# Second-layer attention masks on the vector engine: edge-bit extraction moved to its own double buffer and issued one chunk ahead

A Trainium2 kernel in raw Bass, reviewed for correctness before it was run.

## The reference

~~~python
import numpy as np
import jax
import jax.numpy as jnp
def _softmax(x, axis=-1):
    return jax.nn.softmax(x, axis=axis)
def _gelu(x):
    return jax.nn.gelu(x, approximate=True)
def _silu(x):
    return jax.nn.silu(x)
def _sigmoid(x):
    return jax.nn.sigmoid(x)
def _layernorm(x, axis=-1, eps=1e-05):
    m = jnp.mean(x, axis=axis, keepdims=True)
    v = jnp.var(x, axis=axis, keepdims=True)
    return (x - m) / jnp.sqrt(v + eps)
def _scatter_add(tgt, idx, src, axis=0):
    return tgt.at[idx].add(src)
def _segment_sum(src, seg, n):
    return jax.ops.segment_sum(src, seg, n)
kernel_name = 'mk_adj_resnorm_d2_adj_r2_7cbf16'
def setup_inputs(seed: int=0):
    np.random.seed(seed)
    _w = jnp.asarray
    def _rec_inputs():
        import jax
        import jax.numpy as jnp
        _gk = jax.random.key(seed)
        x = -0.0005207 + 1.001 * jax.random.normal(jax.random.fold_in(_gk, 1), (8192, 128), jnp.float32)
        _a = jax.random.bernoulli(jax.random.fold_in(_gk, 2), 0.000976562, (8192, 8192))
        _a = jnp.logical_or(_a, jnp.swapaxes(_a, -1, -2))
        _a = jnp.logical_or(_a, jnp.eye(8192, dtype=bool))
        adj = _a.astype(jnp.int32)
        return (x, adj)
    x, adj = _rec_inputs()
    def _L0_gnn_setup():
        import jax, jax.numpy as jnp
        import numpy as np
        N = 4096
        IN_F = 128
        OUT_F = 128
        key = jax.random.key(seed)
        k_v, k_adj, k1, k2, k3, kb = jax.random.split(key, 6)
        stdv = 1.0 / np.sqrt(OUT_F)
        V = jax.random.normal(k_v, (N, IN_F), dtype=jnp.float32)
        adj = jax.random.randint(k_adj, (N, N), 0, 4, dtype=jnp.int32)
        w1 = jax.random.uniform(k1, (IN_F, OUT_F), jnp.float32, -stdv, stdv)
        w2 = jax.random.uniform(k2, (IN_F, OUT_F), jnp.float32, -stdv, stdv)
        w3 = jax.random.uniform(k3, (IN_F, OUT_F), jnp.float32, -stdv, stdv)
        bias = jax.random.uniform(kb, (OUT_F,), jnp.float32, -stdv, stdv)
        return {'V': V, 'adj': adj, 'w1': w1, 'w2': w2, 'w3': w3, 'bias': bias}
    _L0_gnn_all = _L0_gnn_setup()
    _L0_gnn_in = {k: v for k, v in _L0_gnn_all.items() if k in ('w1', 'w2', 'w3', 'bias')}
    del _L0_gnn_all
    def _L1_gnn_setup():
        import jax, jax.numpy as jnp
        import numpy as np
        NEG_INF = -9000000000000000.0
        LEAKY_SLOPE = 0.01
        key = jax.random.key(seed)
        ks = jax.random.split(key, 8)
        N, D = (4096, 128)
        X = jax.random.normal(ks[0], (N, D), dtype=jnp.float32)
        adj = jax.random.randint(ks[1], (N, N), 0, 2, dtype=jnp.int32)
        W = jax.random.normal(ks[2], (D, D), dtype=jnp.float32) * (1.0 / np.sqrt(D))
        b = jax.random.normal(ks[3], (D,), dtype=jnp.float32) * 0.01
        we1 = jax.random.normal(ks[4], (D, 1), dtype=jnp.float32) * (1.0 / np.sqrt(D))
        be1 = jax.random.normal(ks[5], (1,), dtype=jnp.float32) * 0.01
        we2 = jax.random.normal(ks[6], (D, 1), dtype=jnp.float32) * (1.0 / np.sqrt(D))
        be2 = jax.random.normal(ks[7], (1,), dtype=jnp.float32) * 0.01
        return {'X': X, 'adj': adj, 'W': W, 'b': b, 'we1': we1, 'be1': be1, 'we2': we2, 'be2': be2}
    _L1_gnn_all = _L1_gnn_setup()
    _L1_gnn_in = {k: v for k, v in _L1_gnn_all.items() if k in ('W', 'b', 'we1', 'be1', 'we2', 'be2')}
    del _L1_gnn_all
    return {'x': x, 'adj': adj, 'L0_gnn_w1': _L0_gnn_in['w1'], 'L0_gnn_w2': _L0_gnn_in['w2'], 'L0_gnn_w3': _L0_gnn_in['w3'], 'L0_gnn_bias': _L0_gnn_in['bias'], 'L1_gnn_W': _L1_gnn_in['W'], 'L1_gnn_b': _L1_gnn_in['b'], 'L1_gnn_we1': _L1_gnn_in['we1'], 'L1_gnn_be1': _L1_gnn_in['be1'], 'L1_gnn_we2': _L1_gnn_in['we2'], 'L1_gnn_be2': _L1_gnn_in['be2']}
def reference(x, adj, L0_gnn_w1, L0_gnn_w2, L0_gnn_w3, L0_gnn_bias, L1_gnn_W, L1_gnn_b, L1_gnn_we1, L1_gnn_be1, L1_gnn_we2, L1_gnn_be2):
    import jax
    import jax.numpy as jnp
    def _L0_gnn_ref(V, adj, w1, w2, w3, bias):
        import jax, jax.numpy as jnp
        import numpy as np
        N = 4096
        IN_F = 128
        OUT_F = 128
        o1 = jnp.matmul((adj == 1).astype(jnp.float32), jnp.matmul(V, w1))
        o2 = jnp.matmul((adj == 2).astype(jnp.float32), jnp.matmul(V, w2))
        o3 = jnp.matmul((adj == 3).astype(jnp.float32), jnp.matmul(V, w3))
        return o1 + o2 + o3 + bias
    def _L1_gnn_ref(X, adj, W, b, we1, be1, we2, be2):
        import jax, jax.numpy as jnp
        import numpy as np
        NEG_INF = -9000000000000000.0
        LEAKY_SLOPE = 0.01
        h = X @ W.T + b
        e1 = h @ we1 + be1
        e2 = h @ we2 + be2
        e = e1 + e2.T
        e = jnp.where(e >= 0, e, LEAKY_SLOPE * e)
        scores = jnp.where(adj > 0, e, NEG_INF)
        attention = jax.nn.softmax(scores, axis=1)
        return attention @ h
    x = _layernorm(x + _L0_gnn_ref(x, adj, L0_gnn_w1, L0_gnn_w2, L0_gnn_w3, L0_gnn_bias), axis=-1)
    x = _layernorm(x + _L1_gnn_ref(x, adj, L1_gnn_W, L1_gnn_b, L1_gnn_we1, L1_gnn_be1, L1_gnn_we2, L1_gnn_be2), axis=-1)
    return x
_drawn_inputs = setup_inputs
def setup_inputs(seed=0):
    import zlib
    import numpy as np
    out = dict(_drawn_inputs(seed))
    spreads = {}
    factors = {'L1_gnn_b': 6.752}
    for name, (base, spread) in spreads.items():
        noise = np.random.default_rng([zlib.crc32(name.encode()), seed]).standard_normal(out[name].shape)
        drawn = base * np.exp(spread * noise) if base else spread * noise
        out[name] = jnp.asarray(drawn.astype(out[name].dtype))
    for name, factor in factors.items():
        out[name] = (out[name] * factor).astype(out[name].dtype)
    return out
~~~

## The kernel before

This version passed the check below.

Parts that the change does not touch are left out, as marked.

~~~python
from contextlib import ExitStack
import concourse.bass as bass
from concourse import mybir
F32, BF16, F16 = mybir.dt.float32, mybir.dt.bfloat16, mybir.dt.float16
U16, I32 = mybir.dt.uint16, mybir.dt.int32
ALU = mybir.AluOpType
ACT = mybir.ActivationFunctionType
AX = mybir.AxisListType.X
ds = bass.ds
P = 128
D = 128
GT = 4
GR = GT * P
CB = 4
CC = CB * P
NBUF = 4
LO = 2048.0
BSC = 1024.0
SLOPE = 0.01
EPS = 1e-5
STEEP = 1e20
TB = D + 1
SPAN = 16.0
H_MAX = 60.0
NO_EDGE = -9e15
VB = 2 * CB
def build(nc, x, adj, w1, w2, w3, bias, W, b, we1, be1, we2, be2, out):
    N = x.shape[0]
    G = N // GR
    JB = N // P
    NC = N // CC
    NP = 2 * NC
    NQ = 2 * JB // VB
    W_ALL = 16 * 11
    PAIRS = NC // 2
    with ExitStack() as ctx:
        def sb(name, shape, dt):
            return ctx.enter_context(nc.sbuf_tensor(name, shape, dt))
        def sem(name):
            return ctx.enter_context(nc.semaphore(name))
        x1_dram = nc.dram_tensor("x1_scratch", (N, D), F32).ap()
        e1_dram = nc.dram_tensor("e1_scratch", (G, P, GT), F32).ap()
        e2_dram = nc.dram_tensor("e2_scratch", (JB, P), F32).ap()
        edges = sb("edges", [P, JB, GR], U16)
        h_sb = sb("h_sb", [P, JB, D], F32)
        x_in = h_sb
        tab = sb("tab", [P, 2, JB, 2 * TB], F16)
        tab_flat = tab[:, :, :, :].rearrange("p a j c -> p (a j c)")
        o_v, o_a = 0, JB * 2 * D
        o_t = o_a + NBUF * GT * CC
        o_m = o_t + 4 * 2 * GR
        assert o_m + GT * CC <= 2 * JB * 2 * TB or N < 8192
        if N < 8192:
            tab_flat = sb("pass_area", [P, o_m + GT * CC], F16)[:, :]
        v_hl = tab_flat[:, o_v:o_a].rearrange("p (j c) -> p j c", c=2 * D)
        adj_sb = tab_flat[:, o_a:o_t].bitcast(BF16).rearrange("p (n t c) -> p n t c", n=NBUF, t=GT)
        adjT = tab_flat[:, o_t:o_m].bitcast(BF16).rearrange("p (n c) -> p n c", n=4)
        largest = tab_flat[:, o_m:o_m + GT * CC].bitcast(BF16)
        work = sb("work", [P, 6 * CC * CB // 2], F32)
        masks = work[:, :].bitcast(BF16).rearrange("p (k n c) -> p k n c", k=3, n=2)
        gate, pos, neg = masks[:, 0], masks[:, 1], masks[:, 2]
        epi = [work[:, GR * n:GR * (n + 1)].rearrange("p (t c) -> p t c", t=GT) for n in range(6)]
        xg, y_tmp, yT_sb, v_sb, x1_sb, x1T_sb = epi[:6]
        stage = sb("stage", [P, 2, VB, D], F32)
        e1_row = sb("e1_row", [P, 2, GR], F32)
        hf = h_sb[:, :, :].rearrange("p j c -> p (j c)")
        if N < 8192:
            hf = sb("epi1", [P, 5 * GT * TB + 3 * GR], F32)[:, :]
        o_n = 4 * GT * TB
        o_x = o_n + GT * TB
        pos_part, neg_part = [hf[:, n * GT * 2 * TB:(n + 1) * GT * 2 * TB]
                              .rearrange("p (t c) -> p t c", t=GT) for n in range(2)]
        num_den = hf[:, o_n:o_n + GT * TB].rearrange("p (t c) -> p t c", t=GT)
        x1_in, v2, out_sb = [hf[:, o_x + GR * n:o_x + GR * (n + 1)].rearrange("p (t c) -> p t c", t=GT)
                             for n in range(3)]
        tab_f32 = tab[:, :, :, :].rearrange("p a j c -> p (a j c)").bitcast(F32)
        score, e2_row = tab_f32[:, 0:N], tab_f32[:, N:2 * N]
        adj_row = edges[:, :, :].rearrange("p j r -> p (j r)").bitcast(BF16)[:, 0:N]
        prob_T = work[:, 0:CC].rearrange("p (t c) -> p t c", t=CB)
        x1_tile, v_tile, out_tile = [work[:, CC + n * D:CC + (n + 1) * D] for n in range(3)]
        e2_T = work[0:JB, CC + 3 * D:CC + 3 * D + P]
        tile_col = work[:, CC + 4 * D:CC + 4 * D + 8]
        w_sb = [sb(f"w{n}_sb", [P, D], F32)[:, :] for n in (1, 2, 3)]
        W_sb, WT, idf, onesq, hsum = [sb(n, [P, D], F32)[:, :] for n in ("W_sb", "WT", "idf", "onesq", "hsum")]
        idb = sb("idb", [P, P], BF16)
        biases = sb("biases", [P, 2 * D + 2], F32)
        c12 = sb("c12", [P, 2], F32)
        b_sq = sb("b_sq", [P, P], F32)
        b_col = sb("b_col", [P, 1], F32)
        we = sb("we", [P, 2], F32)
        u12 = sb("u12", [P, 2], F32)
        pow2 = sb("pow2", [P, 3, 16], F32)
        scale = sb("scale", [P, 1], F32)
        bits = sb("bits", [P, 16], U16)
        stats = sb("stats", [P, GT, 6], F32)
        mv = sb("mv", [P, GT, 2], F32)
        var = sb("var", [P, GT], F32)
        sd = sb("sd", [P, GT], F32)
        rs = sb("rs", [P, GT], F32)
        zr = sb("zr", [P, GT], F32)
        dn = sb("dn", [P, GT], F32)
        rd = sb("rd", [P, GT], F32)
        e12 = sb("e12", [P, 2, JB], F32)
        cols = sb("cols", [P, 10, JB], F32)
        (e2s, tt, lt, mx, ta, tc, a_row, c_row, bb, dd) = [cols[:, n, :] for n in range(10)]
        top = sb("top", [P, 4], F32)
        tops = sb("tops", [P, 4], F32)
        flag = sb("flag", [P, 2], I32)
        wide = sb("wide", [P, 4], F32)
        ne = sb("ne", [P, 2], F32)
        ps = ctx.enter_context(nc.psum_tensor("ps", [P, 8, GR], F32))
        E0, E1 = ps[:, 6, :], ps[:, 7, :]
        E0t, E1t = [e.rearrange("p (t c) -> p t c", t=GT) for e in (E0, E1)]
        y_high, y_low = ps[:, 4, :], ps[:, 5, :]
        y_high_t, y_low_t = [y.rearrange("p (t c) -> p t c", t=GT) for y in (y_high, y_low)]
        h_all = ps[:, 7, 3 * P:4 * P]
        factor = (mx, tt)
        def turned(n):
            return ps[:, 2 * n:2 * n + 2, :]
        def sems(*names):
            return [sem(n) for n in names]
        s_x, s_w, s_ident, s_const = sems("x_in", "weights_in", "identities", "constants")
        s_bsq, s_setup, s_setc = sems("b_spread", "setup_products", "setup_copied")
        s_vh, s_vr, s_vl = sems("x_high", "x_rest", "x_low")
        s_adj = [sem(f"adj_in_{n}") for n in range(NBUF)]
        s_turn, s_evac, s_mul, s_chk, s_pack = sems("adj_turned", "adjT_ready", "multiplied", "checked", "packed")
        names = ("y_half", "y_ready", "o_ready", "xg_in", "v_ready", "stats_ready",
                 "mean_ready", "var_ready", "sd_ready", "rs_ready", "x1_ready", "x1_turned", "x1T_ready",
                 "h_ready", "xb_ready", "e_ready", "e_copied", "x1_stored", "e1_stored", "scale_ready")
        fast = {name: sem(name) for name in names}
        general = {name: sem("general_" + name) for name in names}
        g_in, g_mask, g_turn, g_evac, g_mul, g_pack, g_zero = sems(
            "general_adj_in", "general_masked", "general_turned", "general_adjT_ready",
# ... lines 134 to 142 left out
        s_row = [sem(f"e1_row_in_{n}") for n in range(2)]
        s_gate, s_bit, s_pos, s_neg, s_used = sems(
            "gates_ready", "edge_bits_ready", "pos_ready", "neg_ready", "masks_used")
        s_acc, s_ppart, s_npart, s_add, s_x1in, s_v2, s_var2, s_sd2, s_out, s_stored = sems(
            "sums_done", "pos_parts_ready", "neg_parts_ready", "parts_added", "x1_in",
            "v2_ready", "var2_ready", "sd2_ready", "out_ready", "out_stored")
        s_num, s_zr, s_dn, s_rd, s_st2, s_mv2, s_rs2 = sems(
            "numerators_ready", "empty_rows", "denominators_ready", "reciprocals_ready", "stats2_ready",
            "mean2_ready", "rs2_ready")
        def ge(eng, s, value):
            if not (isinstance(value, int) and value <= 0):
                eng.wait_ge(s, value)
        def some(eng, lo, hi, body):
# ... lines 156 to 172 left out
        def pe_o(e, S, n, w, first_product):
            e.wait_ge(S["y_ready"], n + 1)
            if not first_product:
                e.wait_ge(S["v_ready"], n)
            for t in range(GT):
                last = e.matmul(E1t[:, t, :], yT_sb[:, t, :], w[:, :], start=True, stop=True)
            last.then_inc(S["o_ready"], 1)
        def sp_xg(e, S, g):
            e.dma_start(xg, x[ds(g * GR, GR), :].rearrange("(t p) f -> p t f", p=P)).then_inc(S["xg_in"], 16)
        def pool_xb(e, S, g):
            e.wait_ge(S["xg_in"], 16 * (g + 1))
            e.tensor_tensor(xg, xg, biases[:, 0:D].unsqueeze(1).broadcast_to([P, GT, D]), ALU.add)\
                .then_inc(S["xb_ready"], 1)
        def dve_v(e, S, n, g, first_product, last_product):
            e.wait_ge(S["o_ready"], n + 1)
            if first_product:
                e.wait_ge(S["xb_ready"], g + 1)
            else:
                e.wait_ge(S["v_ready"], n)
            e.tensor_tensor(v_sb, E1t, xg if first_product else v_sb, ALU.add).then_inc(S["v_ready"], 1)
            if last_product:
                e.wait_ge(S["v_ready"], n + 1)
# ... lines 195 to 207 left out
        def dve_x1(e, S, g):
# ... lines 209 to 211 left out
            for t in range(GT):
                last = e.tensor_scalar(x1_sb[:, t, :], v_sb[:, t, :], mv[:, t, 0:1], rs[:, t:t + 1],
                                       ALU.subtract, ALU.mult)
            last.then_inc(S["x1_ready"], 1)
        def sp_x1(e, S, g):
            e.wait_ge(S["x1_ready"], g + 1)
            e.dma_start(x1_dram[ds(g * GR, GR), :].rearrange("(t p) f -> p t f", p=P), x1_sb)\
                .then_inc(S["x1_stored"], 16)
            e.wait_ge(S["x1_stored"], 16 * (g + 1))
# ... lines 221 to 255 left out
        def multiply(e, slot, j, first, final):
            for jj in range(2):
                for k, y in enumerate((y_high, y_low)):
                    last = e.matmul(y, v_hl[:, ds(j + jj, 1), k * D:(k + 1) * D].rearrange("p a c -> p (a c)"),
                                    adjT[:, slot, jj * GR:(jj + 1) * GR],
                                    start=first and jj == 0, stop=final and jj == 1)
            return last
        def sums_done(e, g, t):
            if t < GT - 1:
                e.wait_ge(s_acc, (GT - 1) * g + t + 1)
            else:
                e.wait_ge(s_used, NC * (g + 1))
        MASKS = [(ALU.is_equal, 1.0, w_sb[0]), (ALU.is_equal, 2.0, w_sb[1]), (ALU.is_equal, 3.0, w_sb[2]),
                 (ALU.is_gt, 0.0, None)]
        NM = len(MASKS)
        blk = ctx.enter_context(nc.Block())
        @blk.sync
        def _(e):
            xt = x.rearrange("(j p) f -> p j f", p=P)
            for v in range(JB // VB):
                ge(e, s_x, 16 * v)
                if v > 1:
                    e.wait_ge(s_adj[(v - 1) % NBUF], 16 * ((v - 1) // NBUF + 1))
# ... lines 279 to 303 left out
            def row_of(g, turn):
                ge(e, s_gate, NC * (g - 1))
                e.dma_start(e1_row[:, turn, :], e1_dram[ds(g, 1)].rearrange("a p t -> a (p t)").broadcast_to([P, GR]))\
                    .then_inc(s_row[turn], 16)
            def x1_of(g):
                e.dma_start(x1_in, x1_dram[ds(g * GR, GR), :].rearrange("(t p) f -> p t f", p=P))\
                    .then_inc(s_x1in, 16)
            def store(g):
                e.wait_ge(s_out, g + 1)
                e.dma_start(out[ds(g * GR, GR), :].rearrange("(t p) f -> p t f", p=P), out_sb)\
                    .then_inc(s_stored, 16)
            row_of(0, 0)
# ... lines 316 to 330 left out
            with e.If(e.value_load(flag[0:1, 1:2], min_val=0, max_val=1) < 1):
# ... lines 332 to 334 left out
                def turn_of1(g, turn, last=False):
                    if not last:
                        row_of(g + 1, 1 - turn)
                    store(g - 1)
# ... lines 339 to 344 left out
        def _(e):
            def load(k, g, c):
                ge(e, s_turn, 2 * (k - NBUF + 1))
                ge(e, s_chk, k - NBUF + 2)
                e.dma_start(adj_sb[:, c % NBUF], adj[ds(g * GR, GR), c * CC:(c + 1) * CC]
                            .rearrange("(t p) c -> p t c", p=P)).then_inc(s_adj[c % NBUF], 16)
            for c in range(NBUF):
# ... lines 352 to 373 left out
            with e.If(e.value_load(flag[0:1, 0:1], min_val=0, max_val=1) > 0):
                with e.Fori(0, G) as g:
                    pool_xb(e, general, g)
                    for m in range(NM):
                        with e.Fori(0, NC) as c:
                            e.wait_ge(g_turn, 2 * ((g * NM + m) * NC + c) + 2)
                            e.dma_start(adj_sb[:, 0], adj[ds(g * GR, GR), ds(c * CC, CC)]
                                        .rearrange("(t p) c -> p t c", p=P)).then_inc(g_in, 16)
                all_tops(2)
# ... lines 383 to 387 left out
            with e.If(e.value_load(flag[0:1, 1:2], min_val=0, max_val=1) < 1):
                def full(q):
                    v, k = divmod(q, 2)
                    sl = slice(v * VB, (v + 1) * VB)
                    ge(e, s_low, q - 1)
                    e.tensor_tensor(stage[:, k], h_sb[:, sl, :],
                                    factor[k][:, sl].unsqueeze(2).broadcast_to([P, VB, D]),
# ... lines 395 to 405 left out
        def _(e):
# ... lines 407 to 415 left out
            def split_rest(v):
                e.wait_ge(s_vh, v + 1)
                sl = slice(v * VB, (v + 1) * VB)
                e.tensor_tensor(x_in[:, sl, :], x_in[:, sl, :], v_hl[:, sl, 0:D], ALU.subtract).then_inc(s_vr, 1)
            def pack(g, c):
                e.wait_ge(s_evac, 2 * (g * NC + c) + 2)
                dst = edges[:, CB * c:CB * (c + 1), :].rearrange("p j r -> p (j r)")
                two = 2 * (c % 2)
                src = adjT[:, two:two + 2, :].rearrange("p n c -> p (n c)")
                if isinstance(g, int) and g == 0:
                    e.tensor_copy(dst, src).then_inc(s_pack, 1)
                else:
                    e.wait_ge(s_pack, (g - 1) * NC + c + 1)
                    e.tensor_tensor(dst, dst, src, ALU.add).then_inc(s_pack, 1)
            def group(g):
                first = isinstance(g, int)
                for c in range(NC):
# ... lines 433 to 438 left out
                    if first and c % 2 == 0 and c < NC - 2:
                        split_rest(c // 2 + 1)
                    if not first:
                        if c == spot(5):
                            dve_v(e, fast, g - 1, g - 1, True, True)
# ... lines 444 to 491 left out
            with e.If(e.value_load(flag[0:1, 0:1], min_val=0, max_val=1) > 0):
# ... lines 493 to 495 left out
                with e.Fori(0, G) as g:
                    for m, (compare, value, w) in enumerate(MASKS):
                        with e.Fori(0, NC) as c:
# ... lines 499 to 502 left out
                            if w is None:
                                e.wait_ge(g_evac, 2 * (k + 1) + 2)
                                dst = edges[:, ds(c * CB, CB), :].rearrange("p j r -> p (j r)")
                                e.tensor_tensor(dst, dst, adjT[:, 0:2, :].rearrange("p n c -> p (n c)"),
                                                ALU.add).then_inc(g_pack, 1)
                        if w is not None:
                            n = g * (NM - 1) + m
                            e.wait_ge(g_mul, (n + 1) * NC)
# ... lines 511 to 530 left out
            with e.If(e.value_load(flag[0:1, 1:2], min_val=0, max_val=1) > 0):
# ... lines 532 to 535 left out
                with e.Fori(0, JB) as i:
# ... lines 537 to 545 left out
                    e.reduce_max(m, score, AX).then_inc(wd["max"], 1)
                    e.wait_ge(wd["max"], i + 1)
                    e.tensor_scalar(nm, m, -1.0, None, ALU.mult).then_inc(wd["max_negated"], 1)
                    e.wait_ge(wd["exp"], i + 1)
                    e.reduce_sum(den, score, AX).then_inc(wd["sum"], 1)
                    e.wait_ge(wd["sum"], i + 1)
                    e.reciprocal(rden, den).then_inc(wd["scale"], 1)
                    e.wait_ge(wd["scale"], 2 * i + 1)
                    e.wait_ge(wd["x1_in"], 16 * (i + 1))
                    e.wait_ge(wd["product"], NC * (i + 1))
                    e.scalar_tensor_tensor(v_tile, E1[:, 0:D], rden, x1_tile, ALU.mult, ALU.add).then_inc(wd["v"], 1)
                    e.wait_ge(wd["v"], i + 1)
                    e.bn_stats(stats[:, 0, :], v_tile).then_inc(wd["stats"], 1)
                    e.wait_ge(wd["stats"], i + 1)
                    e.memset(w_var, 0.0)
                    e.bn_aggr(mv[:, 0, :], stats[:, 0, :]).then_inc(wd["mean"], 1)
                    e.wait_ge(wd["mean"], i + 1)
                    e.tensor_scalar(w_var, mv[:, 0, 1:2], EPS, None, ALU.add).then_inc(wd["var"], 1)
                    e.wait_ge(wd["sd"], i + 1)
                    e.reciprocal(w_rs, w_sd).then_inc(wd["scale"], 1)
                    e.wait_ge(wd["scale"], 2 * i + 2)
                    e.tensor_scalar(out_tile, v_tile, mv[:, 0, 0:1], w_rs, ALU.subtract, ALU.mult)\
                        .then_inc(wd["out"], 1)
                    e.wait_ge(wd["stored"], 16 * (i + 2))
            with e.If(e.value_load(flag[0:1, 1:2], min_val=0, max_val=1) < 1):
                e.tensor_scalar(ne[:, 0:1], tops[:, 1:2], -1.0, None, ALU.mult)
                e.tensor_scalar(ne[:, 1:2], tops[:, 1:2], -SLOPE, None, ALU.mult).then_inc(s_exps, 1)
                e.tensor_scalar(e2s, e2, STEEP, None, ALU.mult).then_inc(s_exps, 1)
                link(e.tensor_scalar(tt, e1, tops[:, 1:2], None, ALU.add))
                link(e.tensor_scalar(lt, tt, SLOPE, None, ALU.mult))
                link(e.tensor_tensor(mx, tt, lt, ALU.max))
                e.tensor_tensor(ta, tt, mx, ALU.subtract)
                e.tensor_tensor(tc, lt, mx, ALU.subtract).then_inc(s_exps, 1)
                e.wait_ge(s_exps, 3)
                for k, (f, full_scale) in enumerate(((bb, BSC * LO), (dd, LO))):
                    e.wait_ge(s_exp, k + 1)
                    e.tensor_scalar(factor[k], f, full_scale, None, ALU.mult).then_inc(s_factor, 1)
                for k in range(2):
                    e.wait_ge(s_factor, k + 1)
                    one = tab[:, k, :, D]
                    link(e.tensor_scalar(one, factor[k], 1.0 / LO, None, ALU.mult))
                    e.scalar_tensor_tensor(tab[:, k, :, TB + D], one, -LO, factor[k], ALU.mult, ALU.add)
                e.wait_ge(s_exp, 3)
                e.tensor_scalar(a_row, a_row, 1.0 / BSC, None, ALU.mult).then_inc(s_factor, 1)
                def low(q):
                    v, k = divmod(q, 2)
                    sl = slice(v * VB, (v + 1) * VB)
                    e.wait_ge(s_high, q + 1)
                    e.scalar_tensor_tensor(tab[:, k, sl, TB:TB + D], tab[:, k, sl, 0:D], -LO, stage[:, k],
                                           ALU.mult, ALU.add).then_inc(s_low, 1)
                def chunk(g, c, n):
                    k = g * NC + c
                    ge(e, s_used, k - 1)
                    u = neg[:, n].bitcast(U16)
                    e.tensor_scalar(u, edges[:, c * CB:(c + 1) * CB, :].rearrange("p j r -> p (j r)"),
                                    bits[:, ds(g, 1)], None, ALU.bitwise_and).then_inc(s_bit, 1)
                    e.wait_ge(s_bit, k + 1)
                    e.wait_ge(s_gate, k + 1)
                    e.tensor_tensor(pos[:, n], u, gate[:, n], ALU.min).then_inc(s_pos, 1)
                    e.wait_ge(s_pos, k + 1)
                    e.tensor_tensor(neg[:, n], u, pos[:, n], ALU.subtract).then_inc(s_neg, 1)
                def neg_parts(g):
                    e.wait_ge(s_hsc, 1)
                    for t in range(GT):
                        sums_done(e, g, t)
                        e.tensor_scalar(neg_part[:, t, :], ps[:, GT + t, 0:2 * TB], c_row[:, ds(g * GT + t, 1)],
                                        None, ALU.mult).then_inc(s_npart, 1)
                def add_low(g):
                    e.wait_ge(s_add, g + 1)
                    e.scalar_tensor_tensor(num_den, pos_part[:, :, TB:2 * TB], 1.0 / LO,
                                           pos_part[:, :, 0:TB], ALU.mult, ALU.add).then_inc(s_num, 1)
                def fill_empty(g):
                    num, den = num_den[:, :, 0:D], num_den[:, :, D]
                    e.wait_ge(s_num, g + 1)
                    e.tensor_scalar(zr[:, :], den, 0.0, None, ALU.is_equal).then_inc(s_zr, 1)
                    e.wait_ge(s_zr, g + 1)
                    e.scalar_tensor_tensor(dn[:, :], zr[:, :], float(N), den, ALU.mult, ALU.add)
                    for t in range(GT):
                        last = e.scalar_tensor_tensor(num[:, t, :], hsum[:, :], zr[:, t:t + 1], num[:, t, :],
                                                      ALU.mult, ALU.add)
                    last.then_inc(s_dn, 1)
                def add_x1(g):
                    e.wait_ge(s_dn, g + 1)
                    e.reciprocal(rd[:, :], dn[:, :]).then_inc(s_rd, 1)
                    e.wait_ge(s_x1in, 16 * (g + 1))
                    e.wait_ge(s_rd, g + 1)
                    for t in range(GT):
                        last = e.scalar_tensor_tensor(v2[:, t, :], num_den[:, t, 0:D], rd[:, t:t + 1],
                                                      x1_in[:, t, :], ALU.mult, ALU.add)
                    last.then_inc(s_v2, 1)
                def statistics(g):
                    e.wait_ge(s_v2, g + 1)
                    for t in range(GT):
                        last = e.bn_stats(stats[:, t, :], v2[:, t, :])
                    last.then_inc(s_st2, 1)
                def variance(g):
                    e.wait_ge(s_st2, g + 1)
                    e.memset(var[:, :], 0.0)
                    for t in range(GT):
                        last = e.bn_aggr(mv[:, t, :], stats[:, t, :])
                    last.then_inc(s_mv2, 1)
                    e.wait_ge(s_mv2, g + 1)
                    e.tensor_scalar(var[:, :], mv[:, :, 1], EPS, None, ALU.add).then_inc(s_var2, 1)
                def scale_down(g):
                    e.wait_ge(s_sd2, g + 1)
                    e.reciprocal(rs[:, :], sd[:, :]).then_inc(s_rs2, 1)
                    e.wait_ge(s_rs2, g + 1)
                    for t in range(GT):
                        last = e.tensor_scalar(out_sb[:, t, :], v2[:, t, :], mv[:, t, 0:1], rs[:, t:t + 1],
                                               ALU.subtract, ALU.mult)
                    last.then_inc(s_out, 1)
                STEPS = [(0, neg_parts), (4, add_low), (5, fill_empty), (7, add_x1), (8, statistics),
                         (9, variance), (13, scale_down)]
                def group1(g):
                    known = isinstance(g, int)
                    for c in range(NC):
                        if known and g == 0 and c % 2:
                            low(c - 1)
                            low(c)
                        chunk(g, c, c % 2)
                        if known and g == 1 and c == 0:
                            e.wait_ge(s_hs, 1)
                            e.tensor_copy(hsum[:, :], h_all).then_inc(s_hsc, 1)
                        for k, step in STEPS:
                            if not (known and g == 0) and c == spot(k):
                                step(g - 1)
                group1(0)
                group1(1)
                some(e, 2, G, group1)
                for _, step in STEPS:
                    step(G - 1)
        @blk.scalar
        def _(e):
            def double(S, g):
                if isinstance(g, int) and g == 0:
                    e.activation(scale[:, :], pow2[:, 0, 0:1], ACT.Copy).then_inc(S["scale_ready"], 1)
                    e.wait_ge(S["scale_ready"], 1)
                else:
                    e.activation(scale[:, :], scale[:, :], ACT.Copy, scale=2.0).then_inc(S["scale_ready"], 1)
                    e.wait_ge(S["scale_ready"], g + 1)
            e.wait_ge(s_const, 1)
            double(fast, 0)
            def split_high(v):
                sl = slice(v * VB, (v + 1) * VB)
                e.wait_ge(s_x, 16 * (v + 1))
                e.activation(v_hl[:, sl, 0:D], x_in[:, sl, :], ACT.Copy).then_inc(s_vh, 1)
            def split_low(v):
                sl = slice(v * VB, (v + 1) * VB)
                e.wait_ge(s_vr, v + 1)
                e.activation(v_hl[:, sl, D:2 * D], x_in[:, sl, :], ACT.Copy, scale=LO).then_inc(s_vl, 1)
            def group(g):
                first = isinstance(g, int)
                if not first:
                    double(fast, g)
                for c in range(NC):
                    for i in range(2):
                        q = g * NP + 2 * c + i
                        slot = (2 * c + i) % 4
                        e.wait_ge(s_turn, q + 1)
                        ge(e, s_mul, q - 3)
                        ge(e, s_pack, g * NC + c - 1)
                        e.activation(adjT[:, slot, :], turned(i), ACT.Relu,
                                     scale=scale[:, :]).then_inc(s_evac, 1)
                    if first and c < NC - 2:
                        (split_low if c % 2 else split_high)(c // 2 + 1)
                    if not first:
                        if c == spot(6):
                            act_sd(e, fast, g - 1)
                        if c == spot(10):
                            act_x1T(e, fast, g - 1)
# ... lines 716 to 755 left out
            with e.If(e.value_load(flag[0:1, 1:2], min_val=0, max_val=1) < 1):
# ... lines 757 to 762 left out
                def high(q):
                    v, k = divmod(q, 2)
                    e.wait_ge(s_full, q + 1)
                    e.activation(tab[:, k, v * VB:(v + 1) * VB, 0:D], stage[:, k], ACT.Copy, scale=1.0 / LO)\
                        .then_inc(s_high, 1)
                def chunk(g, c, n, turn):
                    ge(e, s_pos, g * NC + c - 1)
                    for jj in range(CB):
                        j = c * CB + jj
                        last = e.activation(gate[:, n, jj * GR:(jj + 1) * GR].rearrange("p (t c) -> p t c", t=GT),
                                            e1_row[:, turn, :].rearrange("p (c t) -> p t c", t=GT), ACT.Relu,
                                            bias=e2s[:, j:j + 1], scale=STEEP)
                    last.then_inc(s_gate, 1)
                def pos_parts(g):
# ... lines 777 to 779 left out
                    for t in range(GT):
                        sums_done(e, g, t)
                        e.activation(pos_part[:, t, :], ps[:, t, 0:2 * TB], ACT.Copy,
                                     scale=a_row[:, ds(g * GT + t, 1)]).then_inc(s_ppart, 1)
                def act_sd2(g):
                    e.wait_ge(s_var2, g + 1)
                    e.activation(sd[:, :], var[:, :], ACT.Sqrt).then_inc(s_sd2, 1)
                def group1(g, turn, last=False):
                    e.wait_ge(s_row[turn], 8 * (g - turn) + 16)
                    for c in range(NC):
                        if isinstance(g, int) and g == 0 and c % 2:
                            high(c - 1)
                            high(c)
                        chunk(g, c, c % 2, turn)
                        if not (isinstance(g, int) and g == 0):
                            if c == spot(1):
                                pos_parts(g - 1)
# ... lines 797 to 803 left out
        def _(e):
            e.wait_ge(s_ident, 4)
            def group(g):
                first = isinstance(g, int)
                for i in range(NP + 2):
                    if i < NP:
                        c = i // 2
                        if i % 2 == 0:
                            e.wait_ge(s_adj[c % NBUF], 16 * (NC // NBUF * g + c // NBUF + 1))
                        ge(e, s_evac, g * NP + i - 1)
                        turn(e, c % NBUF, i % 2, i % 2).then_inc(s_turn, 1)
                    if i >= 2:
                        q = i - 2
                        if first and q % 4 == 0:
                            e.wait_ge(s_vl, q // 4 + 1)
                        if q == 0 and not first:
                            e.wait_ge(fast["y_ready"], g)
                        if i >= NP:
                            e.wait_ge(s_evac, g * NP + q + 1)
                        multiply(e, q % 4, 2 * q, q == 0, q == NP - 1).then_inc(s_mul, 1)
                        if not first and q % 2:
                            c = q // 2
                            if c == spot(3):
# ... lines 827 to 843 left out
            with e.If(e.value_load(flag[0:1, 0:1], min_val=0, max_val=1) > 0):
                e.sem_inc(g_turn, 2)
                with e.Fori(0, G) as g:
                    for m, (_, _, w) in enumerate(MASKS):
                        n = g * (NM - 1) + m
                        def chunk(c, start, stop):
                            k = (g * NM + m) * NC + c
                            e.wait_ge(g_mask, k + 1)
# ... lines 852 to 854 left out
                            for i in range(2):
                                if w is not None:
                                    e.wait_ge(g_evac, 2 * k + i + 3)
                                    last = multiply(e, i, c * CB + 2 * i, start and i == 0, stop and i == 1)
                            if w is not None:
                                last.then_inc(g_mul, 1)
                        chunk(0, True, False)
                        some(e, 1, NC - 1, lambda c: chunk(c, False, False))
                        chunk(NC - 1, False, True)
                        if w is not None:
                            pe_o(e, general, n, w, m == 0)
                    pe_x1T(e, general, g)
                    pe_h(e, general, g)
            e.wait_ge(s_wide, 1)
            with e.If(e.value_load(flag[0:1, 1:2], min_val=0, max_val=1) > 0):
# ... lines 870 to 873 left out
                with e.Fori(0, JB) as i:
                    e.wait_ge(wd["exp"], i + 1)
                    for c in range(NC):
                        k = i * NC + c
                        e.wait_ge(wd["copied"], k + 1)
                        for jj in range(CB):
                            last = e.transpose(E0t[:, jj, :], score[:, c * CC + jj * P:c * CC + (jj + 1) * P], idf)
                        last.then_inc(wd["turned"], 1)
                        e.wait_ge(wd["copied"], k + 2)
                        for jj in range(CB):
                            last = e.matmul(E1[:, 0:D], prob_T[:, jj, :],
                                            h_sb[:, c * CB + jj, :],
                                            start=c + jj == 0, stop=c * CB + jj == JB - 1)
                        last.then_inc(wd["product"], 1)
            with e.If(e.value_load(flag[0:1, 1:2], min_val=0, max_val=1) < 1):
                def pair(g, c2, start=False, stop=False):
                    for n in range(2):
                        c = 2 * c2 + n
                        e.wait_ge(s_neg, g * NC + c + 1)
                        if isinstance(g, int):
                            e.wait_ge(s_low, 2 * (c2 + 1))
                        for t in range(GT):
                            if start and n == 0:
                                ge(e, s_ppart, GT * (g - 1) + t + 1)
                                ge(e, s_npart, GT * (g - 1) + t + 1)
                                if t == GT - 1 and not isinstance(g, int):
                                    e.wait_ge(s_hsc, 1)
                            for jj in range(CB):
                                lhs = slice(jj * GR + t * P, jj * GR + (t + 1) * P)
                                for k, mask in enumerate((pos, neg)):
                                    last = e.matmul(ps[:, t + GT * k, 0:2 * TB], mask[:, n, lhs],
                                                    tab[:, k, ds(c * CB + jj, 1), :].rearrange("p a c -> p (a c)"),
                                                    start=start and n == 0 and jj == 0,
                                                    stop=stop and n == 1 and jj == CB - 1)
                            if stop and n == 1 and t < GT - 1:
                                last.then_inc(s_acc, 1)
                        last.then_inc(s_used, 1)
                        if isinstance(g, int):
                            for j in range(c * CB, (c + 1) * CB):
                                last = e.matmul(h_all, onesq[:, :], h_sb[:, j, :], start=False, stop=j == JB - 1,
                                                skip_group_check=True)
# ... lines 915 to 921 left out
_INS = ["x", "adj", "L0_gnn_w1", "L0_gnn_w2", "L0_gnn_w3", "L0_gnn_bias", "L1_gnn_W", "L1_gnn_b",
        "L1_gnn_we1", "L1_gnn_be1", "L1_gnn_we2", "L1_gnn_be2"]
def kernel(**inputs):
# ... lines 925 to 929 left out
    for name in _INS:
        a = np.ascontiguousarray(inputs[name])
        arrays[name] = a
        args.append(nc.dram_tensor(name, a.shape, mybir.dt.from_np(a.dtype), kind="ExternalInput").ap())
    out = nc.dram_tensor("out", inputs["x"].shape, F32, kind="ExternalOutput").ap()
# ... lines 935 to 937 left out
~~~

## The change

The vector engine builds a positive and a negative mask per chunk from the packed edge bits and the gate. The change splits that work into `edge_bits`, `pos_mask` and `neg_mask`. From row group 2 on, the bits go to a two-slot buffer `bit_buf`, placed in the part of `h_sb` that is free by then. The bits of chunk c+1 are extracted between the positive and negative masks of chunk c, so the extraction no longer waits for the matmuls of chunk c-1 and the waits between dependent instructions are covered by other work.

~~~diff
--- before.py
+++ after.py
@@ -64,9 +64,9 @@
         stage = sb("stage", [P, 2, VB, D], F32)
         e1_row = sb("e1_row", [P, 2, GR], F32)
         hf = h_sb[:, :, :].rearrange("p j c -> p (j c)")
         if N < 8192:
-            hf = sb("epi1", [P, 5 * GT * TB + 3 * GR], F32)[:, :]
+            hf = sb("epi1", [P, 5 * GT * TB + 3 * GR + CC * CB], F32)[:, :]
         o_n = 4 * GT * TB
         o_x = o_n + GT * TB
         pos_part, neg_part = [hf[:, n * GT * 2 * TB:(n + 1) * GT * 2 * TB]
                               .rearrange("p (t c) -> p t c", t=GT) for n in range(2)]
@@ -79,8 +79,10 @@
         prob_T = work[:, 0:CC].rearrange("p (t c) -> p t c", t=CB)
         x1_tile, v_tile, out_tile = [work[:, CC + n * D:CC + (n + 1) * D] for n in range(3)]
         e2_T = work[0:JB, CC + 3 * D:CC + 3 * D + P]
         tile_col = work[:, CC + 4 * D:CC + 4 * D + 8]
+        o_b = o_x + 3 * GR
+        bit_buf = hf[:, o_b:o_b + CC * CB].bitcast(U16).rearrange("p (n c) -> p n c", n=2)
         w_sb = [sb(f"w{n}_sb", [P, D], F32)[:, :] for n in (1, 2, 3)]
         W_sb, WT, idf, onesq, hsum = [sb(n, [P, D], F32)[:, :] for n in ("W_sb", "WT", "idf", "onesq", "hsum")]
         idb = sb("idb", [P, P], BF16)
         biases = sb("biases", [P, 2 * D + 2], F32)
@@ -592,19 +594,21 @@
                     sl = slice(v * VB, (v + 1) * VB)
                     e.wait_ge(s_high, q + 1)
                     e.scalar_tensor_tensor(tab[:, k, sl, TB:TB + D], tab[:, k, sl, 0:D], -LO, stage[:, k],
                                            ALU.mult, ALU.add).then_inc(s_low, 1)
-                def chunk(g, c, n):
-                    k = g * NC + c
-                    ge(e, s_used, k - 1)
-                    u = neg[:, n].bitcast(U16)
+                def edge_bits(g, c, u):
                     e.tensor_scalar(u, edges[:, c * CB:(c + 1) * CB, :].rearrange("p j r -> p (j r)"),
                                     bits[:, ds(g, 1)], None, ALU.bitwise_and).then_inc(s_bit, 1)
+                def pos_mask(g, c, u):
+                    k = g * NC + c
                     e.wait_ge(s_bit, k + 1)
                     e.wait_ge(s_gate, k + 1)
-                    e.tensor_tensor(pos[:, n], u, gate[:, n], ALU.min).then_inc(s_pos, 1)
+                    ge(e, s_used, k - 1)
+                    e.tensor_tensor(pos[:, c % 2], u, gate[:, c % 2], ALU.min).then_inc(s_pos, 1)
+                def neg_mask(g, c, u):
+                    k = g * NC + c
                     e.wait_ge(s_pos, k + 1)
-                    e.tensor_tensor(neg[:, n], u, pos[:, n], ALU.subtract).then_inc(s_neg, 1)
+                    e.tensor_tensor(neg[:, c % 2], u, pos[:, c % 2], ALU.subtract).then_inc(s_neg, 1)
                 def neg_parts(g):
                     e.wait_ge(s_hsc, 1)
                     for t in range(GT):
                         sums_done(e, g, t)
@@ -657,13 +661,25 @@
                 STEPS = [(0, neg_parts), (4, add_low), (5, fill_empty), (7, add_x1), (8, statistics),
                          (9, variance), (13, scale_down)]
                 def group1(g):
                     known = isinstance(g, int)
+                    if not known:
+                        edge_bits(g, 0, bit_buf[:, 0])
                     for c in range(NC):
                         if known and g == 0 and c % 2:
                             low(c - 1)
                             low(c)
-                        chunk(g, c, c % 2)
+                        if known:
+                            u = neg[:, c % 2].bitcast(U16)
+                            ge(e, s_used, g * NC + c - 1)
+                            edge_bits(g, c, u)
+                            pos_mask(g, c, u)
+                            neg_mask(g, c, u)
+                        else:
+                            pos_mask(g, c, bit_buf[:, c % 2])
+                            if c + 1 < NC:
+                                edge_bits(g, c + 1, bit_buf[:, (c + 1) % 2])
+                            neg_mask(g, c, bit_buf[:, c % 2])
                         if known and g == 1 and c == 0:
                             e.wait_ge(s_hs, 1)
                             e.tensor_copy(hsum[:, :], h_all).then_inc(s_hsc, 1)
                         for k, step in STEPS:
~~~

## The check

The check is the build for the chip, then a run in the instruction-level simulator with its race detector on. The run must end, and the outputs must be finite and agree with the reference within bounds. The ways it can end:

A. it passes
B. a data race: two accesses to the same memory (SBUF, PSUM or DRAM) that nothing orders, a PSUM bank conflict among them
C. a semaphore race: a wait that different increments can meet, or an increment or clear that is not ordered with a wait and can change what the wait sees
D. deadlock or hang: instructions wait on each other for ever, whether the build finds the cycle, the simulator stops, or the run times out
E. NaN or inf turns up in an output or on the way
F. wrong values: finite, but they differ from the reference by more than the check allows
G. a read of memory that was never written or still holds another tile's data, or an access out of bounds
H. the build refuses the kernel: no space, an operand or instruction that the hardware rules do not allow, or a check of the builder such as low-precision accumulation
I. the chip stops the program with an error

## The review, before the run

Sizes below use N = 8192, so G = 16, JB = 64 and NC = 16.

**Placement of `bit_buf`.** `o_n` = 2064, `o_x` = 2580 and `o_b` = 2580 + 1536 = 4116. The last older view, `out_sb`, ends exactly at 4116. `bit_buf` takes float columns 4116 to 6164 of the 8192 in `hf`, which gives 4096 uint16, two slots of 2048. One chunk of `edges` is 4 × 512 = 2048, so shapes match. For smaller N, `epi1` grows by `CC * CB`, exactly the amount needed. The slice starts on a 4-byte word, so the uint16 view is aligned. Safe.

**Aliasing with `h_sb`.** Its remaining readers are Pool's `full` and PE's `h_all` products.
- `full` is finished before DVE leaves group 0. `low(0)` to `low(15)` each wait `s_high`, and `high` waits `s_full`.
- The `h_all` products run only for a Python-integer g on PE. DVE waits `s_hs` at g = 1, c = 0, before copying `hsum`.
- `bit_buf` is first written at g = 2, because groups 0 and 1 still use `neg[:, c % 2].bitcast(U16)`. Safe, assuming the omitted PE lines raise `s_hs` on the last product, as the existing `hsum` copy already needs.

**`s_bit`.** Groups 0 and 1 give 32 increments. Each later group gives one before the loop and 15 inside it, 16 in all. `edge_bits` of chunk k is always the (k+1)-th and precedes `pos_mask(k)`, which waits k+1. The same wait covers the later read in `neg_mask(k)`.

**`pos` and `neg` against PE.** `ge(e, s_used, k - 1)` now stands in `pos_mask`, before the writes of both `pos[:, c % 2]` and `neg[:, c % 2]`. It covers the PE reads of chunk k-2 in the same slot. The early `edge_bits` no longer touches `neg`, so it needs no such wait. In groups 0 and 1 the bits still land in `neg`, and an extra `ge` before `edge_bits` keeps the old order.

**`gate`.** ACT waits `s_pos` of chunk k-2 before refilling a slot, and `pos_mask` waits `s_gate` k+1. Unchanged.

**Deadlock.** At c = 0, `neg_parts(g-1)` needs PE's previous group, whose masks are all issued. `pos_mask` at c = 1 needs `s_used` ≥ 16g, which is that finished group. At c = 2 it needs 16g + 1, which PE reaches after the c = 0 masks and the partial-sum copies. No cycle.

**Reuse of `bit_buf`, the least trusted place.** The order is `neg_mask(c-1)`, `pos_mask(c)`, `edge_bits(c+1)`. The last writes the slot that `neg_mask(c-1)` read. No wait covers that read:
- `s_bit` k+1 was raised before it.
- `s_gate` k+1 implies only `pos_mask(k-2)`.
- `s_used` k-1 implies only `neg_mask(k-2)`.

This is therefore a write after a read on one in-order engine, protected by program order with one instruction between. The Trainium skill's VectorE page warns of same-engine reads after writes. Here the older instruction only reads, and the younger write follows it through the same strict-FIFO engine.

The passing version seems to contain the same pattern on ACT. `double` overwrites `scale` right after the last `Relu` of a group read it. PE's turn wait proves only the `Relu` instructions up to q-2 complete. That suggests the detector accepts a same-engine write after a read. Against this, `e.wait_ge(s_exps, 3)` on DVE looks like a guard for just such a reuse of `mx` and `tt`.

At the group boundary, `edge_bits(g, 0)` rewrites slot 0, last read at c = 14. `neg_mask(15)` waited for `pos_mask(15)`, issued after that read, so this case is covered.

The write-after-write in a slot is covered by the `s_bit` wait of chunk k-1.

**Numerics.** Operands, dtypes and operations are the same; only the location of the bits changes. Every slot is written before it is read.

Chances: A 74, B 16, C 1, D 2, E 1, F 2, G 1, H 2, I 1.

Forecast: A

## The result

The version failed with a data race.

~~~text
RaceCondition: Single-core race (core 0)
WRITE(h_sb) without proper synchronization with prior op READ(h_sb) which is DVE instruction #1086, but this WRITE is only synchronized with DVE instructions through #1085.
Prior Instruction I-2010 : DVE TensorTensor wait:S[pos_ready]>=R[DVE_tmp_2000] out=[dt.bfloat16@work_set+8192:[[12288, 128], [1, 2048]]] in=[dt.uint16@h_sb_set+8232:[[16384, 128], [1, 2048]], dt.bfloat16@work_set+4096:[[12288, 128], [1, 2048]]] op=AluOpType.subtract  update:S[neg_ready]++1
Current Instruction I-2062 : DVE TensorScalarPtr out=[dt.uint16@h_sb_set+8232:[[16384, 128], [1, 2048]]] in=[dt.uint16@edges_set+4096:[[32768, 128], [1, 2048]], dt.uint16@bits_set:R[DVE_tmp_1996][[16, 128], [1, 1]]] op0=AluOpType.bitwise_and reverse0=False op1=AluOpType.bypass reverse1=False apply_transpose=False is_tensor_scalar_addr=False is_scalar_tensor_tensor=False is_tensor_tensor_scan=False negate_second_output=False  update:S[edge_bits_ready]++1
~~~

## The repair

A later version passed the same check. Against the failing version:

~~~diff
--- before.py
+++ after.py
@@ -657,32 +657,34 @@
                     for t in range(GT):
                         last = e.tensor_scalar(out_sb[:, t, :], v2[:, t, :], mv[:, t, 0:1], rs[:, t:t + 1],
                                                ALU.subtract, ALU.mult)
                     last.then_inc(s_out, 1)
                 STEPS = [(0, neg_parts), (4, add_low), (5, fill_empty), (7, add_x1), (8, statistics),
                          (9, variance), (13, scale_down)]
                 def group1(g):
                     known = isinstance(g, int)
                     if not known:
+                        e.wait_ge(s_neg, g * NC)
                         edge_bits(g, 0, bit_buf[:, 0])
                     for c in range(NC):
                         if known and g == 0 and c % 2:
                             low(c - 1)
                             low(c)
                         if known:
                             u = neg[:, c % 2].bitcast(U16)
                             ge(e, s_used, g * NC + c - 1)
                             edge_bits(g, c, u)
                             pos_mask(g, c, u)
                             neg_mask(g, c, u)
                         else:
                             pos_mask(g, c, bit_buf[:, c % 2])
                             if c + 1 < NC:
+                                e.wait_ge(s_neg, g * NC + c)
                                 edge_bits(g, c + 1, bit_buf[:, (c + 1) % 2])
                             neg_mask(g, c, bit_buf[:, c % 2])
                         if known and g == 1 and c == 0:
                             e.wait_ge(s_hs, 1)
                             e.tensor_copy(hsum[:, :], h_all).then_inc(s_hsc, 1)
                         for k, step in STEPS:
                             if not (known and g == 0) and c == spot(k):
                                 step(g - 1)
                 group1(0)
~~~

## Which parts matter

Each of these was run through the same check:

- only the part of the repair at lines 666 to 666 (from `edge_bits(g, 0, bit_buf[:, 0])`) of the failing version: failed with a data race, as before
- only the part of the repair at lines 680 to 680 (from `edge_bits(g, c + 1, bit_buf[:, (c + 1) % 2])`) of the failing version: passed the check

## Why

**The fault.** In the loop for row group 2 onward, `edge_bits` for chunk c+1 overwrites a `bit_buf` slot that `neg_mask` of chunk c-1 read, and from c = 1 on no wait in the three mask helpers covers that read:

```
pos_mask(g, c, bit_buf[:, c % 2])
if c + 1 < NC:
    edge_bits(g, c + 1, bit_buf[:, (c + 1) % 2])
neg_mask(g, c, bit_buf[:, c % 2])
```

**Placing the message.**
- `o_b` = 4116 floats is 8232 uint16 elements, so `h_sb_set+8232` is slot 0.
- The write reads `edges_set+4096`. At 2048 elements per chunk that is chunk 2, so this is `edge_bits(g, 2, …)`, issued at c = 1.
- The earlier read subtracts `work_set+4096`, which is `pos[:, 0]`, and writes `work_set+8192`, which is `neg[:, 0]`. Before c = 1 in the same group, that is `neg_mask` of chunk 0.
- The register that holds g is not printed as a value.

**Order on the vector engine.**
1. c = 0: `pos_mask(0)`, `edge_bits(1)`, `neg_mask(0)`.
2. c = 1: `pos_mask(1)`, `edge_bits(2)`, `neg_mask(1)`.

`edge_bits(2)` carries no wait. The nearest wait for this engine's own work is the `s_bit` wait in `pos_mask(1)`, which `edge_bits(1)` meets. That instruction stands directly before `neg_mask(0)`.

This fits the text: the read is #1086 and the write is "only synchronized with DVE instructions through #1085". That #1085 is `edge_bits(1)` is inferred from code order.

The other waits do not help. `s_gate` k+1 implies only `pos_mask` of chunk k-2. `s_used` k-1 implies only the masks of chunk k-2. From c = 1 on, the rotation's own waits leave the ordering one instruction short. A trip that follows a step which waits on its own increment made after that read, as `fill_empty` does with `s_zr`, is covered by that wait.

**Why c = 0 is safe.**
- `edge_bits(g, 0)` rewrites slot 0, last read, from group 3 on, by chunk 14 of the previous group. `neg_mask` of chunk 15 waited for `pos_mask` of chunk 15, which was issued after that read.
- `edge_bits(g, 1)` rewrites slot 1, last read, from group 3 on, by `neg_mask` of chunk 15 of the previous group. `pos_mask(g, 0)` has by then waited on `s_bit` for `edge_bits(g, 0)`, which was issued after that read.

**The repair.** The line that cures it is the one in the loop:

```
e.wait_ge(s_neg, g * NC + c)
```

`neg_mask` of chunk k makes increment k+1 of `s_neg`. For k = g·NC + c − 1 that is g·NC + c, so the wait is met only when the last reader of the slot has completed. It is a true completion order, not a way around the check. It cannot block for ever, because that `neg_mask` precedes it on the same engine.

The runs of parts decide the rest. This line alone passed. The wait of `g * NC` before the loop, alone, failed as before. Since the loop line passed without it, the check does not need it: the first write of a group was already ordered.

**Not settled.** How much of the hoped-for overlap remains with the added wait was not shown. The helpers `some` and `spot` are left out, so what else stands between the two instructions on that trip is not known beyond `pos_mask(1)`.

## On a chip

Harm on a chip looks unlikely, but no run on one is shown. The Trainium skill describes the vector engine's queue as strict FIFO and reports that its measured same-engine stale reads vanish with one intervening vector instruction; here the older access is the read, and `pos_mask` with 2048 elements per partition stands between it and the overwrite. The skill's measurements concern a read after a write, so safety for this write after a read is an inference.

## The review in hindsight

The review found the right pair of instructions and showed that `s_bit`, `s_gate` and `s_used` all miss the read. It then closed the point with "protected by program order with one instruction between" and gave B only 16. The assumption left unchecked was that the detector accepts program order on one engine for a write after a read.

Its support was `double` overwriting `scale` on the scalar engine: "That suggests the detector accepts a same-engine write after a read." What follows the last shown lines of that group is left out (716 to 755), so whether a wait stands there could not be read. It was no evidence either way.

The shown code pointed the other way. On the vector engine, `e.wait_ge(s_exps, 3)` waits for that engine's own increment, after `ta` and `tc` have read `mx` and `tt` and before `factor` overwrites them. The review saw this line, called it a guard "for just such a reuse", and still let the weaker example win.

The old order also had a covering own-engine wait: `neg_mask` waited on `s_pos` before the next chunk's bits were written. The rotation placed the overwrite ahead of that wait.

Its account of the group boundary was right. The run with only the pre-loop wait, which failed as before, and the run with only the loop wait, which passed, agree with it.

## What to carry to other kernels

When a producer is moved one step ahead into a double buffer, find the last reader of the slot it overwrites and the latest instruction that its waits prove complete; the two can be off by exactly one. This race detector did not accept program order on the vector engine as ordering for this write after a read, so check that some wait or an explicit drain proves the reader complete. Check the steady trip of a rotated loop as well as its first write: here the loop wait alone passed and the pre-loop wait alone did not.
